# A change to a kernel

A Trainium2 kernel in raw Bass. Each change is traced through the code before it is run; then its result is given, and at the end why.

## The inputs

From the reference program:

~~~python
kernel_name = 'mk_vit_tower_cls_d4_tok_img768_r4_af86bf'
~~~

The reference program's inputs, by name, type and shape:

~~~text
x: float32 [64, 64, 64, 3]
cls_tok: float32 [1, 1, 192]
L0_tok_W: float32 [768, 192]
L0_tok_b: float32 [192]
L0_tok_pos_emb: float32 [16, 192]
L0_attn_qkv_w: float32 [576, 192]
L0_attn_qkv_b: float32 [576]
L0_attn_proj_w: float32 [192, 192]
L0_attn_proj_b: float32 [192]
L0_attn_q_norm_w: float32 [16]
L0_attn_k_norm_w: float32 [16]
L0_ffn_norm1_w: float32 [192]
L0_ffn_w_qkv: float32 [192, 1152]
L0_ffn_w_out: float32 [768, 192]
L0_ffn_norm2_w: float32 [192]
L0_ffn_w_router: float32 [192, 16]
L0_ffn_w_gate_up: float32 [16, 192, 768]
L0_ffn_w_down: float32 [16, 384, 192]
L1_attn_A_real: float32 [192, 64]
L1_attn_A_imag: float32 [192, 64]
L1_attn_B_mat: float32 [192, 64]
L1_attn_C_mat: float32 [192, 64]
L1_attn_log_delta: float32 [192]
L1_ffn_w1: float32 [768, 192]
L1_ffn_b1: float32 [768]
L1_ffn_alpha_w1: float32 [768]
L1_ffn_alpha_a1: float32 [192]
L1_ffn_w2: float32 [192, 768]
L1_ffn_b2: float32 [192]
L1_ffn_alpha_w2: float32 [192]
L1_ffn_alpha_a2: float32 [768]
L2_attn_qkv_w: float32 [576, 192]
L2_attn_qkv_b: float32 [576]
L2_attn_qkv_B: float32 [576, 192]
L2_attn_proj_w: float32 [192, 192]
L2_attn_proj_b: float32 [192]
L2_attn_proj_B: float32 [192, 192]
L2_ffn_moe0_W1: float32 [192, 768]
L2_ffn_moe0_b1: float32 [768]
L2_ffn_moe0_W2: float32 [768, 192]
L2_ffn_moe0_b2: float32 [192]
L2_ffn_A1_W: float32 [5, 192, 768]
L2_ffn_A1_b: float32 [5, 768]
L2_ffn_A2_W: float32 [5, 768, 192]
L2_ffn_A2_b: float32 [5, 192]
L2_ffn_G_W: float32 [6, 192, 2]
L2_ffn_mids: int32 [64]
L3_attn_sp_w: float32 [16, 192]
L3_attn_sp_b: float32 [16]
L3_attn_in_w: float32 [576, 192]
L3_attn_in_b: float32 [576]
L3_attn_out_w: float32 [192, 192]
L3_attn_out_b: float32 [192]
L3_attn_qw: float32 []
L3_ffn_Wg: float32 [192, 4]
L3_ffn_bg: float32 [4]
L3_ffn_W1: float32 [4, 192, 768]
L3_ffn_b1: float32 [4, 768]
L3_ffn_W2: float32 [4, 768, 192]
L3_ffn_b2: float32 [4, 192]
~~~

## The kernel

This version passes the check below. Parts that the changes do not touch are left out, as marked.

~~~python
from contextlib import ExitStack
import numpy as np
import concourse.bass as bass
from concourse import mybir
from concourse.alu_op_type import AluOpType as ALU
F32 = mybir.dt.float32
BF16 = mybir.dt.bfloat16
I32 = mybir.dt.int32
U32 = mybir.dt.uint32
ACT = mybir.ActivationFunctionType
AX_X = mybir.AxisListType.X
B = 64
NP = 16
N = NP + 1
# ... lines 15 to 23 left out
GI = 8
GPC = IC // GI
NG = B // GI
GW = GI * N
# ... lines 28 to 35 left out
KVH = 3
WD = 64
# ... lines 38 to 45 left out
MASKED = -1e30
# ... lines 47 to 49 left out
    def sb(self, name, shape, dt=F32):
        return self.ctx.enter_context(self.nc.sbuf_tensor(name, shape, dt))
# ... lines 52 to 78 left out
class Norm:
    def __init__(self, env, name, x, done, counts, var_banks=(1,) * NC, left=0):
        self.env, self.x, self.done, self.counts, self.var_banks = env, x, done, counts, list(var_banks)
# ... lines 82 to 99 left out
        nc, env = self.env.nc, self.env
# ... lines 101 to 103 left out
    def centre(self, dve, c):
        nc, env = self.env.nc, self.env
        dve.wait_ge(self.mean_ready, c + 1)
        nc.vector.tensor_tensor(chunk(self.x, c), chunk(env.h, c), env.ps[self.mean_bank][0:HD, None, 0:CW].broadcast_to([HD, 2, CW]),
                                ALU.subtract).then_inc(self.centred, 1)
    def square(self, act, c):
        nc, env = self.env.nc, self.env
# ... lines 111 to 115 left out
        nc, env = self.env.nc, self.env
# ... lines 117 to 124 left out
    def rstd(self, act, c):
        nc, env = self.env.nc, self.env
# ... lines 127 to 131 left out
        nc.scalar.activation(env.rs[:, c % 2], env.rs[:, c % 2], ACT.Exp, scale=-0.5).then_inc(self.rstd_ready, 1)
    def scale(self, dve, c):
        nc, env = self.env.nc, self.env
# ... lines 135 to 146 left out
        self.env, self.region, self.name, self.dram = env, region, name, dram
        self.allocate()
    def sb(self, n, shape, dt=F32):
        return self.region.enter_context(self.env.nc.sbuf_tensor(f"{self.name}_{n}", shape, dt))
# ... lines 151 to 166 left out
class WideWeights(Weights):
    def allocate(self):
        self.wq, self.wk = self.sb("wq", [HD, 2, QH * WD]), self.sb("wk", [HD, 2, KVH * 2 * WD])
        self.wv, self.wo = self.sb("wv", [HD, 2, KVH * WD]), self.sb("wo", [128, QH // 2, D])
# ... lines 171 to 226 left out
def complex_product(link, V, out_re, out_im, a_re, a_im, b_re, b_im, tmp):
    link(V.tensor_tensor(out_re, a_re, b_re, ALU.mult))
    link(V.tensor_tensor(tmp, a_im, b_im, ALU.mult))
    link(V.tensor_tensor(out_re, out_re, tmp, ALU.subtract))
# ... lines 231 to 233 left out
class Response:
    def __init__(self, env, region, dram):
        nc = env.nc
        def sb(n, shape):
            return region.enter_context(nc.sbuf_tensor("response_" + n, shape, F32))
        self.env, self.prm_dram, self.steps = env, dram["prm"], 0
# ... lines 240 to 246 left out
    def on_scalar(self, act):
        nc, d, t = self.env.nc, self.d, self.t
        act.wait_ge(self.dve_step, 2)
        nc.scalar.activation(d[:, :, 1], d[:, :, 0], ACT.Exp, scale=-1.0).then_inc(self.act_step, 1)
# ... lines 251 to 253 left out
        nc.scalar.activation(t[:, 0], t[:, 0], ACT.Exp).then_inc(self.act_step, 1)
# ... lines 255 to 257 left out
    def on_vector(self, dve):
# ... lines 259 to 268 left out
        link(V.tensor_scalar(d[:, :, 4], d[:, :, 2], 1.0, None, ALU.subtract))
        link(V.tensor_tensor(d[:, :, 4], d[:, :, 1], d[:, :, 4], ALU.subtract))
# ... lines 271 to 282 left out
        link(V.tensor_scalar(t[:, 2], t[:, 2], ROUND, None, ALU.subtract))
# ... lines 284 to 288 left out
        link(V.tensor_tensor(t[:, 4], t[:, 4], t[:, 5], ALU.subtract))
# ... lines 290 to 298 left out
    def first_taps(self):
# ... lines 300 to 306 left out
        link(V.tensor_scalar(t[:, 1], abr, 1.0, None, ALU.subtract))
# ... lines 308 to 312 left out
    def first_power(self):
# ... lines 314 to 317 left out
        link(V.tensor_tensor(y[:, :, 1], y[:, :, 1], t[:, 5], ALU.subtract))
# ... lines 319 to 323 left out
    def next_power(self, i):
        V, link, t, tw, sq = self.env.nc.vector, self.link, self.t, self.tw, self.sq
        link(V.tensor_tensor(t[:, 1], tw[:, i], tw[:, i], ALU.mult))
        link(V.tensor_tensor(t[:, 1], t[:, 1], sq[:, i], ALU.subtract))
        link(V.tensor_tensor(tw[:, i + 1], t[:, 1], sq[:, i], ALU.subtract))
        link(V.tensor_tensor(sq[:, i + 1], sq[:, i], sq[:, i], ALU.mult))
        self.power_ready.append(self.dve_steps)
    def on_pool(self, pool, part):
# ... lines 332 to 336 left out
        for i, at, n in (((0, 2, 1), (0, 3, 1), (1, 4, 2), (1, 6, 2)), ((2, 8, 4), (2, 12, 4), (3, 16, 1)))[part]:
# ... lines 338 to 342 left out
            step(V.tensor_tensor(y[:, :, at:at + n], y[:, :, at:at + n], z[:, :, 0:n], ALU.subtract))
        if part == 1:
            pool.sem_inc(self.ready, 1)
    def sum_up(self, dve):
        dve.wait_ge(self.ready, 1)
        self.env.nc.vector.reduce_sum(self.env.taps[:], self.y[:], AX_X)
def stage_tokens(env, patches, w, pos, response, ahead=()):
# ... lines 350 to 440 left out
def stage_narrow_attention(env, name, weights, rms=False, quantum=False, response=None, ahead=(), before=None, left=0, first_rms=None, router=None):
    nc = env.nc
    x, ps = env.x, env.ps
    HP = HN + 1 if quantum else HN
    keys_on_vector = rms or quantum
    with ExitStack() as ctx:
        def sb(n, shape, dt=F32):
            return ctx.enter_context(nc.sbuf_tensor(name + "_" + n, shape, dt))
# ... lines 449 to 455 left out
        vt = sb("vt", [HH * N, 2, GI, 2, HD])
        p = sb("p", [128, 2, 2, HP * N])
        pt = sb("pt", [HH * N, 2, 4, 128])
        mx = sb("mx", [128, 2, 2, HP])
        sm = sb("sm", [128, 2, 2, HP])
# ... lines 461 to 487 left out
        FV = GI // 2 + (1 if quantum else 0)
        scored, vt_ready, vt_evicted = sem("scored"), sem("vt_ready"), sem("vt_evicted")
        maxed, shifted, expd, summed, inverted = (sem(n) for n in ("maxed", "shifted", "expd", "summed", "inverted"))
# ... lines 491 to 506 left out
        def _(pe):
# ... lines 508 to 545 left out
            def scores(g):
# ... lines 547 to 549 left out
                if g >= 1:
                    pe.wait_ge(shifted, g)
                for i in range(GI):
                    i16 = (g % GPC) * GI + i
# ... lines 554 to 561 left out
                for i in range(GI if quantum else 0):
                    i16 = (g % GPC) * GI + i
# ... lines 564 to 568 left out
            def turn_values(g):
# ... lines 570 to 574 left out
                for f in range(GI // 2):
# ... lines 576 to 578 left out
                    for i in range(2):
                        for a in range(2):
                            o = (2 * i + a) * HD
                            last = nc.tensor.transpose(ps[5 + n % 2][0:HH * N, o:o + HD],
                                                       vx[:, c % 2, a, (g % GPC) * GI + 2 * f + i, :], env.ident[0:HD, 0:HD])
                    last.then_inc(vt_ready, 1)
                if quantum:
                    n = g * FV + FV - 1
                    pe.wait_ge(vt_evicted, n - 1)
                    for f in range(2):
                        for a in range(2):
                            o = (g * GI + 4 * f) * N
# ... lines 591 to 593 left out
            def turn_weights(g):
                pe.wait_ge(expd, g + 1)
# ... lines 596 to 605 left out
            def weigh(g):
# ... lines 607 to 612 left out
                for i in range(GI):
# ... lines 614 to 749 left out
        def _(act):
# ... lines 751 to 775 left out
            def take_norms(n):
# ... lines 777 to 780 left out
                fn, arg = ((ACT.Ln, {"bias": tiny[:, 0:1]}), (ACT.Exp, {"scale": 0.5}),
                           (ACT.Ln, {"bias": tiny[:, 1:2]}), (ACT.Exp, {"scale": -1.0}))[n]
# ... lines 783 to 789 left out
            def head_rms(t):
# ... lines 791 to 795 left out
                nc.scalar.activation(rrs[:, t % 2], rrs[:, t % 2], ACT.Exp, scale=-0.5).then_inc(head_rstd, 1)
            def take_values(g):
                for f in range(GI // 2):
# ... lines 799 to 811 left out
            def exponent(g):
                act.wait_ge(shifted, g + 1)
                nc.scalar.activation(p[:, g % 2], p[:, g % 2], ACT.Exp, scale=HW ** -0.5).then_inc(expd, 1)
# ... lines 815 to 837 left out
            if quantum:
                act.wait_ge(gate_in, 16)
                nc.scalar.activation(gate[:, 0:1], gate[:, 0:1], ACT.Exp, scale=-1.0).then_inc(gate_step, 1)
# ... lines 841 to 929 left out
        def _(dve):
# ... lines 931 to 953 left out
            def shift(g):
                s = ps[4][:, 0:2 * HN * N].rearrange("p (f h k) -> p f h k", f=2, k=N)
                pg = p[:, g % 2].rearrange("p f (h k) -> p f h k", k=N)
                dve.wait_ge(scored, g + 1)
                if g >= 2:
                    dve.wait_ge(pt_ready, g - 1)
                if quantum:
                    dve.wait_ge(ov_squared, g + 1)
                    V.tensor_tensor(pg[:, :, HN], osq[:, g % 2, :, 0], osq[:, g % 2, :, 1], ALU.add).then_inc(fid_ready, 1)
                V.reduce_max(mx[:, g % 2, :, 0:HN], s, AX_X).then_inc(maxed, 1)
                if quantum:
                    dve.wait_ge(fid_ready, g + 1)
                    V.reduce_max(mx[:, g % 2, :, HN], pg[:, :, HN], AX_X).then_inc(maxed, 1)
                    dve.wait_ge(maxed, 2 * g + 2)
                    V.tensor_tensor(pg[:, :, HN], pg[:, :, HN], mx[:, g % 2, :, HN, None].broadcast_to([128, 2, N]), ALU.subtract)
                else:
                    dve.wait_ge(maxed, g + 1)
                V.tensor_tensor(pg[:, :, 0:HN], s, mx[:, g % 2, :, 0:HN, None].broadcast_to([128, 2, HN, N]), ALU.subtract)\
                    .then_inc(shifted, 1)
            def total(g):
                pg = p[:, g % 2].rearrange("p f (h k) -> p f h k", k=N)
                dve.wait_ge(expd, g + 1)
                V.reduce_sum(sm[:, g % 2], pg, AX_X).then_inc(summed, 1)
                dve.wait_ge(summed, g + 1)
                V.reciprocal(sm[:, g % 2], sm[:, g % 2]).then_inc(inverted, 1)
                dve.wait_ge(inverted, g + 1)
                if quantum:
                    if g >= 2:
                        dve.wait_ge(qt_ready, g // GPC)
                    for f in range(2):
                        V.scalar_tensor_tensor(px[:, g % 2, f], p[:, g % 2, f, None, HN * N:HP * N].broadcast_to([128, 4, N]),
                                               sm[:, g % 2, f, HN:HP], gated_mask[:, :, None].broadcast_to([128, 4, N]),
                                               ALU.mult, ALU.mult).then_inc(spread, 1)
            def scale_context(g):
# ... lines 988 to 990 left out
                V.tensor_tensor(ct[:, g % 2].rearrange("p f (h d) -> p f h d", d=HW),
                                ps[1][:, 0:2 * D].rearrange("p (f h d) -> p f h d", f=2, d=HW),
                                sm[:, g % 2, :, 0:HN, None].broadcast_to([128, 2, HN, HW]), ALU.mult).then_inc(ct_scaled, 1)
# ... lines 994 to 1026 left out
            for c in range(NC):
# ... lines 1028 to 1030 left out
                if c == 0:
                    shift(0)
                if c >= 1:
                    ln.centre(dve, c - 1)
                shift(2 * c + 1)
# ... lines 1036 to 1043 left out
                if c >= 1:
                    ln.scale(dve, c - 1)
                if not more and first_rms is not None:
                    first_rms.scale(dve, 0)
                scale_context(2 * c + 1)
                if not more and first_rms is not None:
                    first_rms.scale(dve, 1)
                if rms and more:
                    head_scale(c + 1, 2)
                    head_scale(c + 1, 3)
                if more:
                    spread_values(c + 1)
                    shift(2 * c + 2)
                for m in range(2):
                    dve.wait_ge(o_proj, 2 * c + m + 1)
                    hc = chunk(env.h, c)[:, m]
                    V.scalar_tensor_tensor(hc, ps[1 - m][0:HD, 0:CW], ob[:, m:m + 1], hc,
                                           ALU.add, ALU.add).then_inc(added, 1)
            if not left:
                ln.centre(dve, L)
                ln.scale(dve, L)
        return ln
class Rms:
    def __init__(self, env, name, src, dst, w, bank, ready_src=None, per_chunk=1, early=False):
        self.bank = env.ps[bank]
        new_sem = env.handed_sem if early else env.sem
        self.env, self.src, self.dst, self.w, self.ready_src, self.per_chunk = env, src, dst, w, ready_src, per_chunk
        self.squared = new_sem(name + "_squared")
        self.mean_ready = new_sem(name + "_mean_ready")
        self.log_mean = new_sem(name + "_log_mean")
        self.factor_ready = new_sem(name + "_factor_ready")
        self.ready = new_sem(name + "_ready")
    def square(self, act, c):
        nc, env = self.env.nc, self.env
        if self.ready_src is not None:
            act.wait_ge(self.ready_src, self.per_chunk * (c + 1))
        if c >= 2:
            act.wait_ge(self.mean_ready, c - 1)
        nc.scalar.activation(self.sq[:, c % 2], chunk(self.src, c), ACT.Square).then_inc(self.squared, 1)
    def mean(self, pe, c):
        nc, env = self.env.nc, self.env
        pe.wait_ge(self.squared, c + 1)
        if c > 0:
            pe.wait_ge(self.log_mean, c)
        for a in range(2):
            last = nc.tensor.matmul(self.bank[0:HD, 0:CW], env.mean_w, self.sq[:, c % 2, a], start=a == 0, stop=a == 1)
        last.then_inc(self.mean_ready, 1)
    def factor(self, act, c):
        nc, env = self.env.nc, self.env
        act.wait_ge(self.mean_ready, c + 1)
        if c >= 2:
            act.wait_ge(self.ready, 2 * (c - 1))
        nc.scalar.activation(self.rs[:, c % 2], self.bank[0:HD, 0:CW], ACT.Ln, bias=env.rms_eps[0:HD, :]).then_inc(self.log_mean, 1)
        act.wait_ge(self.log_mean, c + 1)
        nc.scalar.activation(self.rs[:, c % 2], self.rs[:, c % 2], ACT.Exp, scale=-0.5).then_inc(self.factor_ready, 1)
    def scale(self, dve, c):
        nc = self.env.nc
        dve.wait_ge(self.factor_ready, c + 1)
        for a in range(2):
            nc.vector.scalar_tensor_tensor(chunk(self.dst, c)[:, a], chunk(self.src, c)[:, a], self.w[0:HD, a:a + 1],
                                           self.rs[:, c % 2], ALU.mult, ALU.mult).then_inc(self.ready, 1)
def stage_wide_attention(env, name, weights, n1, before, router, ahead=()):
    nc = env.nc
    x, x2, ps = env.x, env.x2, env.ps
    JQ = QH // 2
    R = JQ * N
    KC = KVH * N
    KS = KVH * SLOT
    TQK = JQ + KVH
    NT = TQK + 2
    RB = 4
    with ExitStack() as ctx:
        def sb(n, shape, dt=F32):
            return ctx.enter_context(nc.sbuf_tensor(name + "_" + n, shape, dt))
        def sem(n):
            return env.sem(name + "_" + n)
        wq, wk, wv, wo, w_in = weights.wq, weights.wk, weights.wv, weights.wo, weights.w_in
        raw = sb("raw", [128, RB, CW])
        swp = sb("swapped", [128, RB, CW])
        q = sb("q", [128, 2, IC, R])
# ... lines 1124 to 1130 stand in the diff
        pt = sb("pt", [KS, 2, 2, GI, R])
        cx = sb("cx", [128, 2, JQ, CW])
        rsq2, rrs2 = sb("rsq2", [HD, 2, 2, CW]), sb("rrs2", [HD, 2, CW])
        added = sem("added")
        L = NC - 1
        n1.bank, n1.ready_src = ps[0], before.ready
        before.mean_bank = before.var_banks[L] = 1
        n2 = Rms(env, name + "_n2", x, x2, cols(env, "n2w"), 1, added, 2)
        n2.sq, n2.rs = rsq2, rrs2
        zeroed, projected, taken, swapped, sin_done, cos_done, turned = (
            sem(n) for n in ("zeroed", "projected", "taken", "swapped", "sin_done", "cos_done", "turned"))
        scored, masked, maxed, shifted, expd, summed, inverted, normed = (
            sem(n) for n in ("scored", "masked", "maxed", "shifted", "expd", "summed", "inverted", "normed"))
        filled, moved, out_ready, h_added = (sem(n) for n in ("filled", "moved", "out_ready", "h_added"))
        FG = 1 + 6
        FC = GPC * FG
        def fill_of(g, j):
            base = FC * (g // GPC)
            return base + g % GPC if j == 0 else base + GPC + (FG - 1) * (g % GPC) + j - 1
        block = ctx.enter_context(nc.Block())
        @block.sync
        def _(sp):
            for w in ahead:
                w.load(sp)
        @block.tensor
        def _(pe):
            def project(c, t):
                if t == 0:
                    pe.wait_ge(n1.ready, 2 * (c + 1))
                if t >= 2:
                    pe.wait_ge(taken, NT * c + t - 1)
                    if c == 0 and t - 2 < TQK:
                        pe.wait_ge(cos_done, t - 1)
                elif c == 1:
                    pe.wait_ge(taken, NT)
                elif c >= 2:
                    pe.wait_ge(added, 2 * (c - 2) + t + 1)
                if t < TQK:
                    w, at, rows = (wq, 128 * t, 128) if t < JQ else (wk, 128 * (t - JQ), 128)
                else:
                    w, at, rows = (wv, 0, 2 * WD) if t == TQK else (wv, 2 * WD, WD)
                for a in range(2):
                    last = nc.tensor.matmul(ps[2 + t % 2][0:rows, 0:CW], w[:, a, at:at + rows],
                                            chunk(x2, c)[:, a], start=a == 0, stop=a == 1)
                last.then_inc(projected, 1)
            def scores(g):
                c = g // GPC
                pe.wait_ge(turned, TQK * (c + 1))
                if g >= 1:
                    pe.wait_ge(masked, g)
                for i in range(GI):
                    i16 = (g % GPC) * GI + i
                    for e in range(2):
                        last = nc.tensor.matmul(ps[4 + e][0:R, i * KC:(i + 1) * KC], q[e * WD:(e + 1) * WD, c % 2, i16, :],
                                                k[e * WD:(e + 1) * WD, c % 2, :, i16 * N:(i16 + 1) * N], start=True, stop=True)
                last.then_inc(scored, 1)
            def bank(g, j):
                n = fill_of(g, j)
                if n >= 2:
                    pe.wait_ge(moved, n - 1)
                return ps[6 + n % 2]
            def turn_values(g):
                c = g // GPC
                pe.wait_ge(taken, NT * (c + 1))
                to = bank(g, 0)
                for i in range(GI):
                    last = nc.tensor.transpose(to[0:KS, i * WD:(i + 1) * WD],
                                               vs[:, c % 2, (g % GPC) * GI + i].rearrange("p g k -> p (g k)"), env.ident[0:WD, 0:WD])
                last.then_inc(filled, 1)
            def weigh(g, u):
                if u == 0:
                    pe.wait_ge(normed, g + 1)
                if u < 4:
                    to, e = bank(g, 1 + u), u % 2
                    for i in range(4):
                        last = nc.tensor.transpose(to[0:KS, i * R:(i + 1) * R],
                                                   p[:, g % 2, e, 4 * (u // 2) + i].rearrange("p g k -> p (g k)"), env.ident[0:R, 0:R])
                else:
                    j = u - 4
                    pe.wait_ge(moved, fill_of(g, 2 + 2 * j) + 1)
                    to = bank(g, 1 + u)
                    for i in range(4):
                        for e in range(2):
                            last = nc.tensor.matmul(to[e * WD:(e + 1) * WD, i * R:(i + 1) * R], vt[:, g % 2, 4 * j + i, :],
                                                    pt[:, g % 2, e, 4 * j + i, :], start=True, stop=True)
                last.then_inc(filled, 1)
            def project_out(c, parts):
                pe.wait_ge(moved, fill_of(GPC * c + GPC - 1, 6) + 1)
                for m in parts:
                    if c + 1 < NC:
                        pe.wait_ge(taken, NT * (c + 2))
                    else:
                        pe.wait_ge(added, 2 * (c - 1) + m + 1)
                    for j in range(JQ):
                        last = nc.tensor.matmul(ps[2 + m][0:HD, 0:CW], wo[:, j, m * HD:(m + 1) * HD], cx[:, c % 2, j],
                                                start=j == 0, stop=j == JQ - 1)
                    last.then_inc(out_ready, 1)
            pe.wait_ge(w_in, 64)
            for t in range(NT):
                project(0, t)
                if t == 1:
                    before.mean(pe, L)
                if t == 4:
                    before.var(pe, L)
                if t >= 1:
                    env.idle_products(1, 6, 256)
            scores(0)
            turn_values(0)
            for c in range(NC):
                more = c + 1 < NC
                if more:
                    project(c + 1, 0)
                else:
                    env.idle_products(1, 0)
                scores(2 * c + 1)
                turn_values(2 * c + 1)
                if c >= 1:
                    n2.mean(pe, c - 1)
                if not more:
                    env.idle_products(3, 0)
                if more:
                    project(c + 1, 1)
                if c + 2 < NC:
                    n1.mean(pe, c + 2)
                for u in range(6):
                    weigh(2 * c, u)
                    if more:
                        project(c + 1, 2 + u)
                if not more:
                    pe.wait_ge(router.small_in, 16)
                    pe.wait_ge(n2.ready, 2 * c)
                    env.route_early(pe, router, x2, 0, 0, EARLY)
                for u in range(6):
                    weigh(2 * c + 1, u)
                    if more and 8 + u < NT:
                        project(c + 1, 8 + u)
                project_out(c, (0,))
                if more:
                    scores(2 * c + 2)
                    turn_values(2 * c + 2)
                project_out(c, (1,))
            env.idle_products(1, 6)
            n2.mean(pe, NC - 1)
            env.idle_products(3, 6)
        @block.scalar
        def _(act):
            def take(c, t):
                n = NT * c + t
                act.wait_ge(projected, n + 1)
                if t < TQK:
                    r = TQK * c + t
                    if r >= RB:
                        act.wait_ge(turned, r - RB + 1)
                    nc.scalar.activation(raw[:, r % RB], ps[2 + t % 2][:, 0:CW], ACT.Copy).then_inc(taken, 1)
                else:
                    if c >= 2 and t == TQK:
                        act.wait_ge(filled, fill_of(GPC * (c - 2) + GPC - 1, 0) + 1)
                    for v in range(2 if t == TQK else 1):
                        last = nc.scalar.activation(vs[:, c % 2, :, 2 * (t - TQK) + v, 0:N],
                                                    ps[2 + t % 2][v * WD:(v + 1) * WD, 0:CW].rearrange("p (i k) -> p i k", k=N), ACT.Copy)
                    last.then_inc(taken, 1)
            def take_values(g):
                n = fill_of(g, 0)
                act.wait_ge(filled, n + 1)
                if g >= 2:
                    act.wait_ge(filled, fill_of(g - 2, 6) + 1)
# ... lines 1297 to 1303 stand in the diff
                if u < 4:
                    nc.scalar.activation(pt[:, g % 2, u % 2, 4 * (u // 2):4 * (u // 2) + 4].rearrange("p i r -> p (i r)"),
                                         ps[6 + n % 2][0:KS, 0:4 * R], ACT.Copy).then_inc(moved, 1)
                else:
                    if c >= 2:
                        act.wait_ge(out_ready, 2 * (c - 1))
                    o = ((g % GPC) * GI + 4 * (u - 4)) * N
                    nc.scalar.activation(cx[:, c % 2, :, o:o + 4 * N].rearrange("p j (i n) -> p i j n", n=N),
                                         ps[6 + n % 2][:, 0:4 * R].rearrange("p (i j n) -> p i j n", i=4, j=JQ), ACT.Copy).then_inc(moved, 1)
            act.preload_act_table_set("natural_log_exp_and_others")
            for t in range(NT):
                if t == TQK:
                    act.wait_ge(zeroed, 1)
                take(0, t)
                if t == 3:
                    before.square(act, L)
                if t == 5:
                    before.rstd(act, L)
            for c in range(NC):
                more = c + 1 < NC
                take_values(2 * c)
                exponent(2 * c)
                if c >= 1:
                    n2.square(act, c - 1)
                if more:
                    take(c + 1, 0)
                take_values(2 * c + 1)
                if c + 2 < NC:
                    n1.square(act, c + 2)
                if c >= 1:
                    n2.factor(act, c - 1)
                if more:
                    take(c + 1, 1)
                if c + 2 < NC:
                    n1.factor(act, c + 2)
                for u in range(6):
                    move_weighed(2 * c, u)
                    if more:
                        take(c + 1, 2 + u)
                    if u == 2:
                        exponent(2 * c + 1)
                for u in range(6):
                    move_weighed(2 * c + 1, u)
                    if more and 8 + u < NT:
                        take(c + 1, 8 + u)
            n2.square(act, NC - 1)
            n2.factor(act, NC - 1)
        @block.gpsimd
        def _(pool):
            pool.memset(vs[:, :, :, :, N:], 0.0).then_inc(zeroed, 1)
            def table(tab):
                return tab[:, None, :].broadcast_to([128, IC, N])
            def by_token(ap):
                return ap.rearrange("p (i n) -> p i n", n=N)
            def turn(c):
                for t in range(TQK):
                    r = TQK * c + t
                    pool.wait_ge(swapped, r + 1)
                    if c > 0:
                        nc.gpsimd.tensor_tensor(by_token(raw[:, r % RB]), by_token(raw[:, r % RB]), table(env.cos), ALU.mult).then_inc(cos_done, 1)
                    nc.gpsimd.tensor_tensor(by_token(swp[:, r % RB]), by_token(swp[:, r % RB]), table(env.sin), ALU.mult).then_inc(sin_done, 1)
            turn(0)
            pool.memset(p[:], 0.0).then_inc(zeroed, 1)
            for c in range(NC):
                if c + 1 < NC:
                    turn(c + 1)
                pool.wait_ge(added, 2 * c + 2)
                nc.gpsimd.tensor_tensor(chunk(env.h, c), chunk(env.h, c), chunk(x, c), ALU.add).then_inc(h_added, 1)
            pool.wait_ge(h_added, NC)
        @block.vector
        def _(dve):
            def swap(c, t):
                r = TQK * c + t
                dve.wait_ge(taken, NT * c + t + 1)
                nc.vector.stream_shuffle(swp[:, r % RB], raw[:, r % RB], [i ^ 1 for i in range(32)]).then_inc(swapped, 1)
                if c == 0:
                    dve.wait_ge(swapped, r + 1)
                    nc.vector.tensor_tensor(raw[:, r % RB].rearrange("p (i n) -> p i n", n=N),
                                            ps[2 + t % 2][:, 0:CW].rearrange("p (i n) -> p i n", n=N),
                                            env.cos[:, None, :].broadcast_to([128, IC, N]), ALU.mult).then_inc(cos_done, 1)
            def turn(c, t):
                r = TQK * c + t
                dve.wait_ge(cos_done, r + 1)
                dve.wait_ge(sin_done, r + 1)
                if c >= 2 and t == 0:
                    dve.wait_ge(scored, GPC * (c - 1))
                if t < JQ:
                    nc.vector.tensor_tensor(q[:, c % 2, :, t * N:(t + 1) * N], raw[:, r % RB].rearrange("p (i n) -> p i n", n=N),
                                            swp[:, r % RB].rearrange("p (i n) -> p i n", n=N), ALU.add).then_inc(turned, 1)
                else:
                    nc.vector.tensor_tensor(k[:, c % 2, t - JQ], raw[:, r % RB], swp[:, r % RB], ALU.add).then_inc(turned, 1)
            def shift(g):
                sc = env.psall[0:R, 4:6, 0:GI * KC].rearrange("p e (i k) -> p e i k", k=KC)
# ... lines 1397 to 1417 stand in the diff
                swap(0, t)
                if t >= 1:
                    turn(0, t - 1)
                if t == 2:
                    before.centre(dve, L)
                if t == 6:
                    before.scale(dve, L)
            turn(0, TQK - 1)
            dve.wait_ge(zeroed, 2)
# ... lines 1427 to 1436 stand in the diff
                if c >= 1:
                    n2.scale(dve, c - 1)
                if more:
                    swap(c + 1, 2)
                    turn(c + 1, 1)
                normalise(2 * c + 1)
                if more:
                    for t in range(3, TQK):
                        swap(c + 1, t)
                        turn(c + 1, t - 1)
                    turn(c + 1, TQK - 1)
                if c + 2 < NC:
                    n1.scale(dve, c + 2)
                for m in range(2):
                    if m == 1 and more:
                        shift(2 * c + 2)
                    dve.wait_ge(out_ready, 2 * c + m + 1)
                    xc = chunk(x, c)[:, m]
                    nc.vector.tensor_tensor(xc, ps[2 + m][0:HD, 0:CW], xc, ALU.add).then_inc(added, 1)
            n2.scale(dve, NC - 1)
            dve.wait_ge(n2.ready, 2 * NC)
def stage_routed_ffn(env, name, router, experts, src, E, K, TL, norm_out, load_experts=False, out=None):
    nc = env.nc
    ps = env.ps
    top2 = K == 2
    RT = 128
    NR = -(-T // RT)
    LAST = T - (NR - 1) * RT
    FN = EF if top2 else FF
    NH = FN // 128
    BW = 384
    HF = FN // BW
    KU = [HD if top2 else HD + 1, HD]
    assert TL * RT >= T * K + E * (RT - 1) - RT + 1 and TL % 2 == 0
    with ExitStack() as ctx:
        def sb(n, shape, dt=F32):
            return ctx.enter_context(nc.sbuf_tensor(name + "_" + n, shape, dt))
        def sem(n):
            return env.sem(name + "_" + n)
        wr, wu, wd = router.wr, experts.wu, experts.wd
        chosen = sb("chosen", [RT, NR, E])
        lg, pr, t1, t2 = (sb(n, [RT, NR, E]) for n in ("lg", "pr", "t1", "t2"))
        picked, place = sb("picked", [RT, K, NR, E]), sb("place", [RT, K, NR, E])
        before = sb("before", [RT, NR + 1, E])
        r0, r2 = sb("r0", [RT, NR]), sb("r2", [RT, K, NR])
        cnt = sb("cnt", [RT, 4, E])
        tile_cmp, tile_sum, tile_expert = sb("tile_cmp", [1, TL, E]), sb("tile_sum", [1, TL]), sb("tile_expert", [1, TL], I32)
        WIDTH = D if top2 else 2 * D
        LISTS = 2 if top2 else 1
        xtok = sb("xtok", [RT, K, NR, WIDTH])
        xs = sb("xs", [RT, 2, WIDTH])
        back, taken = sb("back", [RT, TL], U32), sb("taken", [RT, TL], U32)
        number, in_tile, lane = (sb(n, [RT, K, NR]) for n in ("number", "in_tile", "lane"))
        xf = sb("xf", [KU[0], 2, 2, RT])
        hid = sb("hid", [RT, 2, FN])
        hidt = sb("hidt", [128, 2, NH, RT])
        ys = sb("ys", [RT, 2, D])
        yb = [xtok[:, k, :, 0:D] for k in range(K)]
        if top2:
            share = sb("share", [RT, 2, NR])
            top8, at8, at = sb("top8", [RT, NR, 8]), sb("at8", [RT, NR, 8], U32), sb("at", [RT, K, NR])
            gs = sb("gs", [RT, 2, BW])
            part, weight = sb("part", [RT, TL]), sb("weight", [RT, K, NR])
            second = sb("second", [RT, TL])
            spare = xtok[:, 1].rearrange("p t d -> p (t d)")
            listed = spare[:, 0:K * NR * LISTS * TL].rearrange("p (k t l i) -> p k t l i", k=K, t=NR, l=LISTS)
            here = spare[:, K * NR * LISTS * TL:K * NR * (LISTS + 1) * TL].rearrange("p (k t i) -> p k t i", k=K, t=NR)
            at_lane = experts.wd[:, E - 4:E].rearrange("p e j d -> p (e j d)").rearrange("p (k t r) -> p k t r", k=K, t=NR)
        else:
            bg, b2 = router.bg, router.b2
            rest = sb("rest", [RT, TL, D])
            listed, here, at_lane = sb("listed", [RT, K, NR, LISTS, TL]), sb("here", [RT, K, NR, TL]), sb("at_lane", [RT, K, NR, RT])
        x_rows, y_rows, AT = env.x_rows[name], env.y_rows if top2 else out, TL * RT
        small_in, w_in = router.small_in, experts.w_in
        routed, exp_in, exp_out, chain = (sem(n) for n in ("routed", "logits_shifted", "logits_exp", "router_steps"))
        zeroed, prefix_ready, rank_ready, lanes_ready, tiles_ready = (
            sem(n) for n in ("zeroed", "prefix_ready", "rank_ready", "lanes_ready", "tiles_ready"))
        xt_ready, xt_moved, rows_out = sem("xt_ready"), sem("xt_moved"), sem("rows_out")
        early_read = sem("early_read")
        lists_ready, taken_ready, listed_read = sem("lists_ready"), sem("taken_ready"), sem("listed_read")
# ... lines 1517 to 1522 left out
        out_turned, added, ones_ready, summed = sem("out_turned"), sem("added"), sem("ones_ready"), sem("summed")
# ... lines 1524 to 1569 left out
        def _(pe):
# ... lines 1571 to 1647 left out
            def turn_out(t):
                pe.wait_ge(summed, t // 2 + 1)
# ... lines 1650 to 1689 left out
        def _(act):
# ... lines 1691 to 1706 left out
            if top2:
                act.wait_ge(exp_in, 1)
                nc.scalar.activation(pr[:], pr[:], ACT.Exp).then_inc(exp_out, 1)
# ... lines 1710 to 1780 left out
        def _(dve):
# ... lines 1782 to 1804 left out
            link(V.reduce_max(r0[:], lg[:], AX_X))
            valid = env.valid[:, :, None].broadcast_to([RT, NR, E])
            if top2:
                V.tensor_tensor(pr[:], lg[:], over(r0), ALU.subtract).then_inc(exp_in, 1)
                dve.wait_ge(exp_out, 1)
                link(V.reduce_sum(r0[:], pr[:], AX_X))
# ... lines 1811 to 1842 left out
            link(V.tensor_scalar(cnt[:, 0], cnt[:, 0], ROUND, ROUND, ALU.add, ALU.subtract))
            link(V.tensor_tensor_scan(cnt[:, 1], env.ones[:, 0:E], cnt[:, 0], 0.0, ALU.mult, ALU.add))
            upto = cnt[:, 1]
            link(V.tensor_tensor(cnt[:, 3], upto, cnt[:, 0], ALU.subtract))
# ... lines 1847 to 1851 left out
            link(V.reduce_sum(r2[:], place[:], AX_X))
            link(V.tensor_scalar(in_tile[:], r2[:], 1.0 / RT, 0.5 / RT - 0.5, ALU.mult, ALU.add))
            link(V.tensor_scalar(in_tile[:], in_tile[:], ROUND, ROUND, ALU.add, ALU.subtract))
# ... lines 1855 to 1871 left out
            link(V.reduce_sum(tile_sum[:], tile_cmp[:], AX_X))
# ... lines 1873 to 1921 left out
            def sum_rows(b):
# ... lines 1923 to 1925 left out
                V.tensor_tensor(both[0], both[0], both[1], ALU.add).then_inc(summed, 1)
# ... lines 1927 to 1951 left out
def stage_convolution(env, name, quant, before, ahead=()):
# ... lines 1953 to 1958 left out
    with ExitStack() as ctx:
        def sb(n, shape, dt=F32):
            return ctx.enter_context(nc.sbuf_tensor(name + "_" + n, shape, dt))
# ... lines 1962 to 2075 left out
        def _(dve):
# ... lines 2077 to 2098 left out
            def quantise(i):
# ... lines 2100 to 2102 left out
                V.tensor_scalar(r[:], w[:], ROUND, ROUND, ALU.add, ALU.subtract).then_inc(rounded, 1)
# ... lines 2104 to 2115 left out
            V.reduce_sum(mean2[:], quant.m2r[:], AX_X)
            link(V.reduce_sum(mean1[:], quant.m1r[:], AX_X))
# ... lines 2118 to 2141 left out
def stage_quantised_ffn(env, name, weights):
# ... lines 2143 to 2146 left out
    with ExitStack() as ctx:
        def sb(n, shape, dt=F32):
            return ctx.enter_context(nc.sbuf_tensor(name + "_" + n, shape, dt))
# ... lines 2150 to 2237 left out
        def _(dve):
            V = nc.vector
            def quant_x(c):
# ... lines 2241 to 2245 left out
                V.tensor_scalar(xq[:, c % 2], xt[:, c % 2], ROUND, ROUND, ALU.add, ALU.subtract).then_inc(x_step, 1)
            def quant_g(c, half):
# ... lines 2248 to 2256 left out
                V.tensor_scalar(gq[:, c % 2, part], gc, ROUND, None, ALU.subtract).then_inc(g_step, 1)
# ... lines 2258 to 2282 left out
def stage_class_ffn(env, name, weights, before, ahead=()):
# ... lines 2284 to 2293 left out
        def sb(n, shape, dt=F32):
            return ctx.enter_context(nc.sbuf_tensor(name + "_" + n, shape, dt))
# ... lines 2296 to 2311 left out
        before.var_banks[L] = 1
# ... lines 2313 to 2480 left out
def constants():
# ... lines 2482 to 2489 left out
    d = np.arange(WD)
    inv = (1.0 / np.float32(THETA) ** (np.arange(0, WD, 2, dtype=np.float32) / np.float32(WD))).astype(np.float32)
# ... lines 2492 to 2494 left out
    causal = np.full((128, KVH * N), MASKED, np.float32)
# ... lines 2496 to 2498 left out
    causal[:len(r)][seen] = 0.0
# ... lines 2500 to 2514 left out
    return [("earlier", earlier), ("valid", valid), ("lane_no", lane_no), ("tile_no", tile_no), ("row_no", row_no), ("slot_no", slot_no), ("expert_no", expert_no), ("same_tile", same_tile), ("same_expert", same_expert), ("ones", ones), ("image_mask", image_mask), ("conj", conj), ("slot_sum", slot_sum), ("cos", cos), ("sin", sin), ("causal", causal),
            ("mean_w", mean_w), ("head_mask", head_mask), ("head_mean", head_mean), ("ident", ident)]
def build(nc, d, out, con_at, con_n):
    ctx = ExitStack()
    with ctx:
        env = Env(nc, ctx)
        env.h = env.sb("h", [HD, 2, T])
        env.h4 = env.h[:, :, :].rearrange("p a (b n) -> p a b n", n=N)
        env.x = env.sb("x", [HD, 2, T])
        env.x2 = env.sb("x2", [HD, 2, T])
        env.taps = env.sb("taps", [HD, 2, N])
        env.sq = env.sb("ln_sq", [HD, 2, 2, CW])
        env.rs = env.sb("ln_rs", [HD, 2, CW])
        env.ln_eps = env.sb("ln_eps", [128, 1])
        env.rms_eps = env.sb("rms_eps", [128, 1])
        env.vec = env.sb("vec", [128, d["vec"].shape[1]])
        env.vec_dram = d["vec"]
        env.vec_in = env.keep_sem("vec_in")
        env.con = env.sb("con", [128, con_n])
        env.con_dram = d["con"]
        env.con_in = env.keep_sem("con_in")
# ... lines 2536 to 2538 left out
        env.mean_w, env.head_mask, env.head_mean, env.ident = con("mean_w", HD), con("head_mask", HD), con("head_mean", HD), con("ident", 128)
        env.ones, env.image_mask, env.conj = con("ones", 128), con("image_mask", 128), con("conj", 128)
        env.slot_sum = con("slot_sum", 128)
        env.earlier, env.valid, env.tile_no = con("earlier", 128), con("valid", 128), con("tile_no", 128)
        env.row_no, env.slot_no, env.expert_no = con("row_no", 128), con("slot_no", 128), con("expert_no", 128)
        env.lane_no = con("lane_no", 128)
        env.same_tile, env.same_expert = con("same_tile", 128), con("same_expert", 128)
        env.x_rows = {"moe": nc.dram_tensor("moe_x_rows", (1 + T, D), F32).ap(),
                      "f3": nc.dram_tensor("f3_x_rows", (1 + T, 2 * D), F32).ap()}
        env.y_rows = nc.dram_tensor("y_rows", (MOE_TILES * 128 + 2 * T, D), F32).ap()
        env.row_zero = env.keep_sem("row_zero")
        env.cos, env.sin, env.causal = con("cos", 128), con("sin", 128), con("causal", QH // 2 * N)
        env.psall = ctx.enter_context(nc.psum_tensor("banks", [128, 8, 512], F32))
        env.ps = [env.psall[:, i, :] for i in range(8)]
# ... lines 2553 to 2593 left out
def prepare(inp):
# ... lines 2595 to 2603 left out
    a["g0_wq"] = halves(w[:, 0:QH * WD])
    wk = w[:, QH * WD:(QH + KVH) * WD].reshape(D, KVH, 1, WD)
    a["g0_wk"] = halves(np.broadcast_to(wk, (D, KVH, 2, WD)).reshape(D, KVH * 2 * WD))
    a["g0_wv"] = halves(w[:, (QH + KVH) * WD:])
# ... lines 2608 to 2662 left out
~~~

## The check

Each version is built for the chip and then run in the instruction-level simulator with its race detector on. The run must end, and the outputs must be finite and agree with the reference within bounds. A version can fail by a data race, a semaphore race, a deadlock, NaN or inf, wrong values, a read of memory that it has not written, or a refusal by the build. The simulator fills memory that was never written with NaN and refuses most reads of bytes that still belong to an earlier tile. The race detector takes semaphore waits and drains, with what follows from them, as order. Queue order serves between TensorE's matmuls and transposes, except in the row-tile case below; on another engine it does not order a compute instruction's write after an earlier compute instruction's read, whatever the distance. It also counts as data races, when nothing orders them, two engines on one PSUM bank and 32-partition quadrant, reads included; two matmuls from different row tiles of one tiling mode into one bank and quadrant; and two Pool instructions in which different Q7 cores both read or both write the same 16 partitions, the cores being counted from each operand's start partition. A wait on an engine's compute instruction covers its earlier compute instructions. Most reads of SBUF or PSUM bytes last written under another tensor's name are refused, padding included.

## Change 1, to the kernel above

~~~diff
--- before.py
+++ after.py
@@ -1124,7 +1124,7 @@
         k = sb("k", [128, 2, KVH, CW])
         vs = sb("vs", [WD, 2, IC, KVH, SLOT])
         vt = sb("vt", [KS, 2, GI, WD])
-        s = sb("s", [R, 2, GI, KC])
+        s = sb("s", [R, 2, 2, GI, KC])
         mx = sb("mx", [R, 2, GI])
         sm = sb("sm", [R, 2, GI])
         p = sb("p", [R, 2, 2, GI, KVH, SLOT])
@@ -1297,7 +1297,7 @@
                 nc.scalar.activation(vt[:, g % 2].rearrange("p i d -> p (i d)"), ps[6 + n % 2][0:KS, 0:GI * WD], ACT.Copy).then_inc(moved, 1)
             def exponent(g):
                 act.wait_ge(shifted, g + 1)
-                nc.scalar.activation(s[:], s[:], ACT.Exp, scale=WD ** -0.5).then_inc(expd, 1)
+                nc.scalar.activation(s[:, g % 2], s[:, g % 2], ACT.Exp, scale=WD ** -0.5).then_inc(expd, 1)
             def move_weighed(g, u):
                 c, n = g // GPC, fill_of(g, 1 + u)
                 act.wait_ge(filled, n + 1)
@@ -1397,21 +1397,21 @@
                 if g >= 1:
                     dve.wait_ge(normed, g)
                 dve.wait_ge(scored, g + 1)
-                nc.vector.tensor_tensor(s[:], sc, env.causal[:, None, None, :].broadcast_to([R, 2, GI, KC]), ALU.add).then_inc(masked, 1)
+                nc.vector.tensor_tensor(s[:, g % 2], sc, env.causal[:, None, None, :].broadcast_to([R, 2, GI, KC]), ALU.add).then_inc(masked, 1)
                 dve.wait_ge(masked, g + 1)
-                nc.vector.reduce_max(mx[:], s[:], AX_X).then_inc(maxed, 1)
+                nc.vector.reduce_max(mx[:], s[:, g % 2], AX_X).then_inc(maxed, 1)
                 dve.wait_ge(maxed, g + 1)
-                nc.vector.tensor_tensor(s[:], s[:], mx[:, :, :, None].broadcast_to([R, 2, GI, KC]), ALU.subtract).then_inc(shifted, 1)
+                nc.vector.tensor_tensor(s[:, g % 2], s[:, g % 2], mx[:, :, :, None].broadcast_to([R, 2, GI, KC]), ALU.subtract).then_inc(shifted, 1)
             def normalise(g):
                 dve.wait_ge(expd, g + 1)
-                nc.vector.reduce_sum(sm[:], s[:], AX_X).then_inc(summed, 1)
+                nc.vector.reduce_sum(sm[:], s[:, g % 2], AX_X).then_inc(summed, 1)
                 dve.wait_ge(summed, g + 1)
                 nc.vector.reciprocal(sm[:], sm[:]).then_inc(inverted, 1)
                 dve.wait_ge(inverted, g + 1)
                 if g >= 2:
                     dve.wait_ge(filled, fill_of(g - 2, 4) + 1)
                 for e in range(2):
-                    last = nc.vector.tensor_tensor(p[:, g % 2, e, :, :, 0:N], s[:, e].rearrange("p i (g k) -> p i g k", k=N),
+                    last = nc.vector.tensor_tensor(p[:, g % 2, e, :, :, 0:N], s[:, g % 2, e].rearrange("p i (g k) -> p i g k", k=N),
                                                    sm[:, e, :, None, None].broadcast_to([R, GI, KVH, N]), ALU.mult)
                 last.then_inc(normed, 1)
             for t in range(TQK):
@@ -1427,10 +1427,10 @@
             shift(0)
             for c in range(NC):
                 more = c + 1 < NC
+                shift(2 * c + 1)
                 normalise(2 * c)
                 if more:
                     swap(c + 1, 0)
-                shift(2 * c + 1)
                 if more:
                     swap(c + 1, 1)
                     turn(c + 1, 0)
~~~

### Trace

1. Hunks in order.
 - Hunk 1: `s` goes from `[R, 2, GI, KC]` to `[R, 2, 2, GI, KC]`, a second slot on a new axis 1.
 - Hunk 2: `exponent(g)` on the Scalar engine reads and writes `s[:, g % 2]`, still waiting on `shifted` and incrementing `expd`.
 - Hunk 3: `shift(g)` and `normalise(g)` on the Vector engine use `s[:, g % 2]`; `mx` and `sm` stay single; `masked`, `maxed`, `shifted`, `summed`, `inverted` and `normed` keep their increments. The context line `dve.wait_ge(normed, g)` under `if g >= 1:` stays.
 - Hunk 4: in the Vector loop, `shift(2 * c + 1)` moves from after `swap(c + 1, 0)` to before `normalise(2 * c)`.

2. Shapes and size. `KVH = 3`, `N = 17`, so `KC = 51` and `GI = 8`. The new axis adds 2 * 8 * 51 * 4 = 3264 bytes per partition. The growth is small and the total cannot be formed, because the other stages' live tensors are partly left out. `s[:, g % 2]` has shape `[R, 2, GI, KC]`, the same as the old `s[:]`, so the operand shapes of the add, reduce, subtract and Exp are unchanged. `s[:, g % 2, e]` has shape `[R, GI, KC]`, and its rearrange to `p i (g k) -> p i g k` with `k=N` gives `[R, GI, 3, 17]`, matching `p[:, g % 2, e, :, :, 0:N]`. Dim 0 still carries the partitions in every operand. These are legal forms.

3. Does any read of the new slot come before its write? For g=1, `masked` is incremented by the add that writes all of `s[:, 1]`, `reduce_max` waits `masked >= 2`, the subtract waits `maxed >= 2`, and Exp waits `shifted >= 2`. For g=0 the same chain holds with 1. Each slot is written whole before it is read, so no unwritten bytes are reached.

4. The single buffers with the moved call. `mx` is written by `reduce_max` in `shift(g)` and last read by the subtract in `shift(g)`. With g=1, would the new `mx` write be ordered after the subtract of g=0? The wait `dve.wait_ge(normed, g)` at the head of `shift` follows `expd`, which follows `shifted`, so where that wait passes the order is there. `sm` belongs only to `normalise`, whose `reduce_sum` for g+1 waits `expd >= g + 2`. That Exp waited on `shifted` from `shift(g + 1)`, which itself waited on `normed >= g + 1`. Order over both buffers therefore rests on the `normed` wait.

5. Can that `normed` wait be met from the new place? Vector queue by hand, starting after the preamble:
 - `dve.wait_ge(zeroed, 2)`: `zeroed` is incremented by the two pool memsets, the second after `turn(0)` on the pool queue. It waits on `swapped` up to `TQK`, all of which the Vector loop `for t in range(TQK)` issues earlier. It passes.
 - `shift(0)`: g=0, the `normed` wait is skipped. `scored >= 1` comes from `scores(0)` on TensorE, which needs `turned >= TQK`, already issued. `masked`, `maxed` and `shifted` each become 1.
 - c=0: `shift(2 * c + 1)` is now first, so g=1. The condition `if g >= 1:` holds and the queue meets `dve.wait_ge(normed, 1)`.

6. Who increments `normed`? The only printed increment is `last.then_inc(normed, 1)` at the end of `normalise(g)`, once per g. `normalise(0)` is the call `normalise(2 * c)`, which now stands after `shift(1)` on the same Vector queue. At the wait, `normed` has had 0 increments. Could another engine supply one? TensorE only waits on it, in `weigh(g, 0)` with `pe.wait_ge(normed, g + 1)`. The Scalar and Pool blocks shown never name it. It is created by this stage's `sem("normed")`, and no printed line gives it another source. The Vector sequencer handles its instructions in its own program order, so it cannot run past a wait to reach `normalise(0)`. The wait for 1 needs an instruction behind the wait.

7. What do the others do then?
 - TensorE: `scores(1)` needs `masked >= 1`, which is there, so `scored` reaches 2. It goes on through `turn_values(1)` to `weigh(0, 0)`, where it waits `normed >= 1` and stops.
 - Scalar: `exponent(0)` runs on `shifted >= 1` and gives `expd = 1`. It continues through values and projections as far as their inputs exist, then `move_weighed(0, 0)` waits on `filled` from `weigh(0, 0)` and stops.
 - Pool: `turn(1)` waits on `swapped` past `TQK`, which only `swap(1, 0)` on the Vector queue gives, and stops.
 All of these depend on the Vector queue.

8. Comparison with the order before the change: `normalise(0)` was issued ahead of `shift(1)`, giving `normed = 1` by the time of the wait. For a middle trip, `shift(2c + 1)` waits `normed >= 2c + 1`, met by normalise(0..2c). After the change only normalise(0..2c - 1) lies in front, giving 2c. Each trip would be one short, the last one included; `shift(2 * c + 2)` is unaffected, since `normalise(2c + 1)` still stands in front of it and gives 2c + 2. The first trip already blocks.

9. Remaining place: could a data race be reported before the block? Up to `shift(0)` the accesses to `s` are slot 0 only. `exponent(0)` waits `shifted >= 1`, and no Vector access to `s` is issued afterwards. The TensorE writes of `scores(1)` into banks 4 and 5 wait `masked >= 1`, which covers the Vector read of those banks. Nothing earlier is disturbed by the diff.

10. Weighing. The double buffer would allow the early shift, but the retained single-buffer wait `dve.wait_ge(normed, g)` forbids it. The stall arises on every schedule, in the first loop trip at g=1. The unformed space total is a minor alternative at 3264 bytes of growth. The forecast is a deadlock of the Vector queue on `normed`.

Verdict before the run: it deadlocks (chance of passing: 2 in 100).

### Result

The version deadlocked.

~~~text
DeadlockException: Deadlock detected!
simulate(): machine quiescent with 18 timeline(s) still parked — deadlock:
  core 0 I-1917: parked on SemWait { wait: SyncWait { sync_type: semaphore, id: 137, ant_name: Some("g0_normed"), wait_mode: sem_ge_imm, wait_value: Some(1), wait_reg: None }, receive_overhead_ns: 12 }
  core 0 I-2673: parked on SemWait { wait: SyncWait { sync_type: semaphore, id: 138, ant_name: Some("g0_filled"), wait_mode: sem_ge_imm, wait_value: Some(3), wait_reg: None }, receive_overhead_ns: 8 }
  core 0 I-2959: parked on SemWait { wait: SyncWait { sync_type: semaphore, id: 119, ant_name: Some("g0_swapped"), wait_mode: sem_ge_imm, wait_value: Some(10), wait_reg: None }, receive_overhead_ns: 35 }
[cut]
~~~

## Trying a fix

Steps 5 and 6 found it: `g0_normed` at 1 fits `shift(1)`, or TensorE's `weigh(0, 0)` behind it; `g0_filled` 3 and `g0_swapped` 10 are step 7's stalls. The list is cut. The doubled `s` needs only `normalise(g - 2)` finished; `mx` is covered by the `masked` wait.

~~~diff
--- before.py
+++ after.py
@@ -1395,6 +1395,6 @@
             def shift(g):
                 sc = env.psall[0:R, 4:6, 0:GI * KC].rearrange("p e (i k) -> p e i k", k=KC)
-                if g >= 1:
-                    dve.wait_ge(normed, g)
+                if g >= 2:
+                    dve.wait_ge(normed, g - 1)
                 dve.wait_ge(scored, g + 1)
                 nc.vector.tensor_tensor(s[:, g % 2], sc, env.causal[:, None, None, :].broadcast_to([R, 2, GI, KC]), ALU.add).then_inc(masked, 1)
~~~

`shift(2c + 1)` then needs `normed` at 2c, which the trips in front supply. The wait on `masked` covers the previous subtract, so `mx` stays ordered. For `sm`, `exponent(2c + 1)` follows `move_weighed(2c, 2)`, hence `weigh(2c, 0)` and its wait on `normed`; the even groups are ordered likewise. The risk is an order elsewhere that leaned on the stricter count. The failing run reached the simulator, so space for `s` sufficed. A pass is likely. Chance of passing: 93 in 100.

The patched version passed the check.

The run confirms that the stall on `normed` is gone and that no race, on `mx` or `sm` included, stood behind it; the patched version was not run on a chip. The patch cures the fault: the wait asks only for the last reader of slot `g % 2`. It keeps all four hunks, with `shift(2 * c + 1)` ahead of `normalise(2 * c)`, and gives up no overlap.

## Why change 1 failed

The deciding rule comes from the code: a queue cannot wait for a count that only its own later instruction supplies. Before the change, `normalise(2 * c)` stood ahead of `shift(2 * c + 1)`, so `dve.wait_ge(normed, g)` could be met.

A chip would hang too (not run): the Trainium skill's page on debugging hangs lists unsatisfiable semaphore waits as a cause.

The trace in hindsight. Steps 5 and 6 decided it, and steps 7 and 8 recount correctly.

Step 4 is false in "Order over both buffers therefore rests on the `normed` wait". For `mx`, `dve.wait_ge(masked, g + 1)` covers the earlier subtract. For `sm` at odd g, `exponent(2 * c + 1)` follows `move_weighed(2 * c, 2)`, whose `filled` wait already implies that `normalise(2 * c)` finished. For even g, the moves of the previous trip serve in the same way. The patched version passes with the weaker wait and single `mx` and `sm`.

The result settles the space doubt of step 2: the program was built and simulated.

To carry over. When a buffer gains a second slot and its producer is moved ahead of the previous consumer on the same queue, recount the reuse wait: it need ask only for the consumer two groups back, and a consumer on that queue that it asks for must be issued before the wait.
